# A change to a kernel

A Trainium2 kernel in raw Bass for eight cores. Each change is traced through the code before it is run; then its result is given, and at the end why.

## The inputs

From the reference program:

~~~python
kernel_name = 'mk_conv_seq_d4_conv_nhwc256_r4_e3513c'
~~~

The reference program's inputs, by name, type and shape, before any split over the cores:

~~~text
x: float32 [8, 56, 56, 64]
L0_conv_w_theta: float32 [64, 32]
L0_conv_b_theta: float32 [32]
L0_conv_w_phi: float32 [64, 32]
L0_conv_b_phi: float32 [32]
L0_conv_w_g: float32 [64, 32]
L0_conv_b_g: float32 [32]
L0_conv_w_out: float32 [32, 64]
L0_conv_b_out: float32 [64]
L1_conv_Wq: float32 [64, 64]
L1_conv_Wk: float32 [64, 64]
L1_conv_Wv1: float32 [64, 64]
L1_conv_Wv2: float32 [64, 64]
L1_conv_Wo: float32 [64, 64]
L1_conv_W1: float32 [64, 128]
L1_conv_b1: float32 [128]
L1_conv_W2: float32 [128, 64]
L1_conv_b2: float32 [64]
L1_conv_g_agg: float32 [64]
L1_conv_be_agg: float32 [64]
L1_conv_g_out: float32 [64]
L1_conv_be_out: float32 [64]
L2_conv_wqkv1: float32 [384, 64]
L2_conv_a1: float32 [1, 16]
L2_conv_g1: float32 [64]
L2_conv_b1: float32 [64]
L2_conv_wqkv2: float32 [384, 64]
L2_conv_a2: float32 [1, 16]
L2_conv_g2: float32 [64]
L2_conv_b2: float32 [64]
L2_conv_wqkv3: float32 [384, 64]
L2_conv_a3: float32 [1, 16]
L2_conv_g3: float32 [64]
L2_conv_b3: float32 [64]
L2_conv_wqkv4: float32 [384, 64]
L2_conv_a4: float32 [1, 16]
L2_conv_g4: float32 [64]
L2_conv_b4: float32 [64]
L2_conv_proj_w: float32 [64, 320]
L2_conv_proj_b: float32 [64]
L2_conv_gp: float32 [64]
L2_conv_bp: float32 [64]
L2_conv_edge_skel: int32 [2, 49]
L2_conv_edge_cay: int32 [2, 120]
L3_conv_w1: float32 [2, 8, 8, 8]
L3_conv_b1: float32 [2, 8, 8]
L3_conv_w2: float32 [2, 8, 8, 8]
L3_conv_b2: float32 [2, 8, 8]
~~~

## The kernel

This version passes the check below. Parts that the changes do not touch are left out, as marked.

~~~python
from contextlib import ExitStack
import numpy as np
import concourse.bass as bass
from concourse import mybir
F32 = mybir.dt.float32
BF16 = mybir.dt.bfloat16
ALU = mybir.AluOpType
ACT = mybir.ActivationFunctionType
AX = mybir.AxisListType
CORES = 8
B, H, W, C = 1, 56, 56, 64
N = H * W
P = 128
def on_chip(nc, ctx, signals, stage):
# ... lines 15 to 18 left out
    return buffer, semaphore, ctx.enter_context(nc.psum_tensor(f"{stage}_banks", [P, 8, 512], F32))
def shifted(ap, offset, dims):
    return bass.AP(ap.tensor, ap.offset + offset, [list(ap.ap[0])] + [list(d) for d in dims])
def wait_for(engine, signal, value):
    if value > 0:
        engine.wait_ge(signal, value)
X_FIRST = 8
X_PARTS = (2, 4)
def load_rows(queue, dst, x, first, rest):
    ROW, NT = 64, H // 2
    pixel = lambda u, t, rows, tiles: bass.AP(x.tensor, x.offset + (2 * t + u) * W * C, [[C, rows], [2 * W * C, tiles], [1, C]])
# ... lines 30 to 35 left out
def nonlocal_stage(nc, signals, x, w_both, w_g, w_out, identity, ident, tokens, later):
    D = w_both.shape[2]
    TT = 2 * W
    NT = N // TT
    ROW = 64
    NQ = 8 * W
    QC = N // NQ
    PER = NQ // TT
    KT = [P] * (N // P) + [N % P]
    NK = len(KT)
# ... lines 46 to 57 left out
    early = [("T", 0), ("T", 1), ("P", (THETA, 0)), ("P", (PHI, 0))]
    AHEAD = 2
    for c in range(1, QC):
        early += [("T", c + 1)] * (c + 1 < QC) + [("P", (PHI, c))] + [("A", (0, c - 1, t)) for t in range(PER)]
# ... lines 62 to 70 left out
    for c in range(QC):
        first = c * PAIRS
        if c + 1 < QC:
            beside[first + PAIRS - 2].append(("R", c + 1))
        if c + 2 < QC:
            beside[first + 2].append(("P", (THETA, c + 2)))
        beside[first + PAIRS].append(("Z", c))
        beside[min(first + PAIRS + 3, UNITS)].append(("Y", c))
    JOBS = early + [job for jobs in beside for job in jobs]
    AT = {job: n for n, job in enumerate(JOBS)}
    OWNER = {"T": "act", "P": "act", "G": "act", "A": "dve", "R": "act", "Z": "act", "Y": "dve"}
# ... lines 82 to 92 left out
    with ExitStack() as ctx:
# ... lines 94 to 102 left out
        part, nmax, left = sb("part", [TT, PER, QC]), sb("nmax", [TT, PER]), sb("left", [TT, 2, PER])
# ... lines 104 to 127 left out
        def _(pe):
# ... lines 129 to 133 left out
            def side_job(n):
# ... lines 135 to 138 left out
                if what == "T" and m == 0:
                    pe.wait_ge(ident_in, 16)
                    pe.wait_ge(x_first, 16 * X_PARTS[0])
                if what == "T" and m == X_FIRST // PER:
                    pe.wait_ge(x_rest, 16 * X_PARTS[1])
                if what == "T":
                    for k in range(PER):
                        mm = pe.transpose(bank[0:C, k * P:(k + 1) * P], x_in[:, m * PER + k, :], ident[:, :])
                if what == "P":
# ... lines 148 to 151 left out
                    pe.wait_ge(act_out, emptied(AT["T", c])[1])
                    mm = pe.matmul(bank[:, 0:NQ], w8[:, 4 * which:4 * which + 4, :].rearrange("p i d -> p (i d)"), xT[:, c * NQ:(c + 1) * NQ], start=True, stop=True)
                if what == "G":
                    tiles = G_PARTS[m]
                    pe.wait_ge(wg_in, 16)
                    pe.wait_ge(act_out, emptied(AT["T", min(2 * m + 1, QC - 1)])[1])
# ... lines 158 to 171 left out
                if what == "Y":
                    pe.wait_ge(y_ready, m + 1)
                    pe.wait_ge(act_out, emptied(AT["Z", m])[1])
# ... lines 175 to 177 left out
                if what == "Z":
# ... lines 179 to 181 left out
                    for k, (rows, tile) in enumerate(summed):
                        r = 32 * (k % 4)
                        mm = pe.matmul(bank[r:r + D, 0:NQ], ones[0:rows, :], tile, start=(k < 4), stop=(k + 4 >= len(summed)))
# ... lines 185 to 236 left out
            at = len(early)
            for n in range(UNITS + 1):
                jobs = list(range(at, at + len(beside[n])))
                at += len(jobs)
# ... lines 241 to 253 left out
        def _(act):
            act.dma_start(ident[:, :], identity).then_inc(ident_in, 16)
# ... lines 256 to 259 left out
            def side_job(n):
# ... lines 261 to 264 left out
                if what == "T":
                    act.activation(xT[0:C, m * NQ:(m + 1) * NQ].rearrange("p (r w) -> p r w", w=W),
                                   bank[0:C, :].rearrange("p (r w) -> p r w", w=ROW)[:, :, 0:W], ACT.Copy).then_inc(act_out, 1)
                if what == "P":
                    which, c = m
                    act.activation(projected[which][:, c * NQ:(c + 1) * NQ], bank[:, 0:NQ], ACT.Copy).then_inc(act_out, 1)
                if what == "R":
                    act.activation(less[:, m * NQ:(m + 1) * NQ], bank[0:LESS, 0:NQ], ACT.Copy).then_inc(act_out, 1)
                if what == "Z":
                    if m >= 2:
                        act.wait_ge(side_mm, AT["Y", m - 2] + 1)
                    act.activation(ysum[:, m % 2, :, 0:W], bank[:, 0:NQ].rearrange("p (r w) -> p r w", w=W), ACT.Copy).then_inc(act_out, 1)
                if what == "G":
                    full = [t for t in G_PARTS[m] if KT[t] == P]
                    ins = act.activation(g[:, full[0]:full[-1] + 1, :], bank[:, 0:len(full) * D].rearrange("p (m a) -> p m a", a=D), ACT.Copy)
                    if G_PARTS[m][-1] == NK - 1:
                        ins = act.activation(g[0:KT[-1], NK - 1, :], bank[0:KT[-1], len(full) * D:(len(full) + 1) * D], ACT.Copy)
                    ins.then_inc(act_out, 1)
            for n in range(len(early)):
                side_job(n)
            at = len(early)
            for n in range(UNITS + 1):
                if n < UNITS:
                    c, u = n // PAIRS, n % PAIRS
                    for m in pair(u):
                        i = tile_of(c, m)
                        act.wait_ge(score_mm, i + 1)
                        if i >= PROBS:
# ... lines 293 to 296 left out
                            else:
                                act.wait_ge(side_mm, AT["Z", cb] + 1)
                        act.activation(probs[0:KT[m], i % PROBS, :], ps[0:KT[m], S_BANKS[i % 4], 0:NQ], ACT.Exp).then_inc(probs_ready, 1)
                if n:
                    for _ in beside[n - 1]:
                        side_job(at)
                        at += 1
            for _ in beside[UNITS]:
                side_job(at)
                at += 1
        @block.vector
        def _(dve):
# ... lines 309 to 316 left out
            dve.tensor_copy(ident_b[:, :], ident[:, :]).then_inc(ident_b_made, 1)
            def side_job(n):
                what, m = JOBS[n]
                if what == "A":
                    c, kc, t = m
                    dve.wait_ge(side_mm, n + 1)
                    dve.tensor_reduce(part[:, t, kc:kc + 1], ps[0:TT, BANK[n], 0:NQ], AX.X, ALU.max).then_inc(dve_out, 1)
# ... lines 324 to 328 left out
            def maxima(c):
                STEPS = 5
                dve.tensor_reduce(nmax[:, :], part[:, :, :], AX.X, ALU.max, negate=True).then_inc(nmax_step, 1)
                rest = nmax[:, :]
                for n in range(PIECES):
                    dve.wait_ge(nmax_step, c * STEPS + 2 * n + 1)
                    ins = dve.tensor_copy(nmax_cols[:, :, :, n], rest.unsqueeze(2).broadcast_to([TT, PER, 2]))
                    if n == PIECES - 1:
                        ins.then_inc(nmax_ready, 1)
                        break
                    ins.then_inc(nmax_step, 1)
# ... lines 340 to 356 left out
            at = len(early)
            for n in range(UNITS + 1):
# ... lines 359 to 362 left out
                for _ in beside[n]:
                    side_job(at)
                    at += 1
        @block.gpsimd
        def _(pool):
# ... lines 368 to 370 left out
            for c in range(QC):
                to = added[:, c % 2, :]
                for m in range(1, ADDED):
                    pool.wait_ge(probs_ready, tile_of(c, m) + 1)
                    if m == 1 and c >= 2:
                        pool.wait_ge(side_mm, AT["Z", c - 2] + 1)
# ... lines 377 to 380 left out
                    pool.tensor_tensor(to, probs[:, tile_of(c, 0) % PROBS, :] if m == 1 else to, probs[:, tile_of(c, m) % PROBS, :], ALU.add).then_inc(adds_done, 1)
def triangle_stage(nc, signals, tokens, turned_or_nodes, k):
    HEADS, DK = 8, 8
    HH = HEADS // 2
    ROW = 64
    TT = 2 * ROW
    NT = H // 2
    CH = 8 * W
    NC = N // CH
    JP = 64
    PAD = JP * W
    GR = 4
    IIS = H // GR
    UI = 8
    NU = H // UI
# ... lines 396 to 402 left out
    FI = (8, IIS - 8)
# ... lines 404 to 407 left out
    DP = DK // 2
    DH = DK // 2
    PITCH = 2 * DK
    TL = 4
# ... lines 412 to 416 left out
    GROUPS = H // 4
# ... lines 418 to 420 left out
    GT = T2 // 2
# ... lines 422 to 424 left out
    ident, smask, wk, wq, wv, wo, w1, w2, b1c, rows, ones, evenodd = (k[n] for n in (
        "ident", "smask", "wk", "wq", "wv", "wo", "w1", "w2", "b1c", "rows", "ones", "evenodd"))
    with ExitStack() as ctx:
# ... lines 428 to 431 left out
        S = sb("S", [P, HH, JP, W])
# ... lines 433 to 435 left out
        E = area[:, 0:2 * TURNED].rearrange("p (b i l) -> p b i l", b=2, l=W)
        V1S = H * DP * PITCH
# ... lines 438 to 440 left out
        v1p, v2s = sb("v1p", [P, H, HH * DK]), sb("v2s", [P, HH, DK, W])
# ... lines 442 to 447 left out
        out_by = [ps[:, OUT_BANK + 2 * f:OUT_BANK + 2 * f + 2, 0:FI[f] * W].rearrange("p b (e x) -> p b e x", e=2) for f in range(2)]
        slot = lambda p: HH - 1 - p
        A = [S[:, slot(p), 0:IIS, :].rearrange("p j l -> p (j l)") for p in range(HH)]
# ... lines 451 to 453 left out
        yT = area[:, 0:H * ROW]
# ... lines 455 to 472 left out
        PREP = [("T", c) for c in range(NC)]
        for c in range(NC):
            PREP += [("K", c), ("Q", c)] + [("V", c // 2 - 1)] * (c % 2 == 0 and c > 0)
        FIRST_V = len(PREP)
        PREP += [("V", c) for c in range(3, NC)]
        BESIDE = {("max", 4): 3, ("max", 9): 4, ("exp", 4): 5, ("exp", 9): 6}
        PREP_BANK = [(V_BANKS + S_BANKS)[n % 8] if n < FIRST_V else V_BANKS[(n - FIRST_V) % 4] for n in range(len(PREP))]
        PREP_BY = {"T": lambda c: "act", "K": lambda c: K_BY[c], "Q": lambda c: "act" if K_BY[c] == "dve" else "dve", "V": lambda c: "act"}
# ... lines 481 to 516 left out
        def _(pe):
# ... lines 518 to 521 left out
            def prepare(n):
# ... lines 523 to 527 left out
                if what == "T":
                    for m in range(4):
                        mm = pe.transpose(pt[0:C, m * P:(m + 1) * P], x_t[:, 4 * c + m, :], ident[:, :])
                if what in "KQ":
                    if what == "K":
                        emptied(PREP_AT["T", c])
# ... lines 534 to 537 left out
                if what == "V":
# ... lines 539 to 558 left out
            for t in range(GROUPS):
# ... lines 560 to 562 left out
                if ("max", t) in BESIDE:
                    prepare(PREP_AT["V", BESIDE["max", t]])
            for t in range(GROUPS):
# ... lines 566 to 570 left out
                if ("exp", t) in BESIDE:
                    prepare(PREP_AT["V", BESIDE["exp", t]])
            def transposes(p, tls):
# ... lines 574 to 576 left out
                for tl in tls:
# ... lines 578 to 580 left out
                    for m in range(TL):
                        mm = pe.transpose(ps[0:JP, t_bank(p, tl), m * P:(m + 1) * P], shifted(S[:, slot(p), 0, :], TL * tl + m, [[W, JP]]), ident[:, :])
# ... lines 583 to 594 left out
            for p in range(HH):
# ... lines 596 to 598 left out
                for u in range(UNITS):
# ... lines 600 to 607 left out
                    for r in range(2):
                        bank, n, per = out_at(2 * ub + r)
                        for dp in range(DH // 2):
                            for g in range(GR):
                                d2 = dh * (DH // 2) + dp
                                at = DK + p % 2 * V1S + ((GR * (2 * ub + r) + g) * DP + d2) * PITCH - 2 * d2
                                mm = pe.matmul(ps[32 * g:32 * g + 2 * DK, bank, 0:2 * per * W].rearrange("p (e x) -> p e x", e=2)[:, :, n * W:(n + 1) * W],
                                               v1s_[:, at:at + 2 * DK], products[:, GR * r + g, 2 * dp:2 * dp + 2, :], start=(n == 0 and d2 == 0), stop=(n == per - 1 and d2 == DP - 1))
# ... lines 616 to 628 left out
            for n in range(4):
                if n % 2 == 0:
                    pe.wait_ge(wo_out, n + 2)
                for t in range(GT * n, GT * n + GT):
                    mm = pe.transpose(ps[0:TT, 2 + n, (t - GT * n) * C:(t - GT * n + 1) * C], yT[0:C, t * TT:(t + 1) * TT], ident[0:C, 0:C])
                mm.then_inc(y_mm, 1)
            def turn_h(c):
# ... lines 636 to 639 left out
                for t in range(*FT[c]):
                    m = t - FT[c][0]
                    mm = pe.transpose(ps[0:C, c % 2, m * TT:(m + 1) * TT], h1[:, t, :], ident[:, :])
# ... lines 643 to 661 left out
        def scaled_copy(engine, e, dst, src, scale):
            return engine.activation(dst, src, ACT.Copy, scale=scale) if e == "act" else engine.tensor_scalar(dst, src, scale, None, ALU.mult)
        def plain_copy(engine, e, dst, src):
            return engine.activation(dst, src, ACT.Copy) if e == "act" else engine.tensor_copy(dst, src)
        def keys_queries(engine, e, values_out=None):
            for n, (what, c) in enumerate(PREP[:FIRST_V]):
                pt, cols = ps[:, PREP_BANK[n], :], slice(c * CH, (c + 1) * CH)
                if what == "T" and e == "act":
                    engine.wait_ge(prep_mm, n + 1)
                    engine.activation(xT[0:C, cols].rearrange("p (r w) -> p r w", w=W), pt[0:C, :].rearrange("p (r w) -> p r w", w=ROW)[:, :, 0:W], ACT.Copy).then_inc(prep_act, 1)
                if what == "T" and e == "dve":
                    engine.wait_ge(prep_act, prepared(n)[1])
                    engine.tensor_copy(xT[C:2 * C, cols], xT[0:C, cols]).then_inc(x_twice, 1)
                if what == "V" and e == "act":
                    values_out(n)
                if what in "KQ" and PREP_BY[what](c) == e:
                    engine.wait_ge(prep_mm, n + 1)
                    if what == "K":
                        for m in range(HH):
                            ins = scaled_copy(engine, e, km[:, slot(m), cols], pt[:, 0:CH], smask[:, m:m + 1])
                    else:
                        ins = plain_copy(engine, e, qT[:, cols], pt[:, 0:CH])
                    ins.then_inc(prep_by[e], 1)
        def turns_out(engine, e, p, tl):
            engine.wait_ge(t_mm, p * NTL + tl + 1)
            for s in range(2):
                ins = plain_copy(engine, e, E[64 * s:64 * s + 64, p % 2, :, TL * tl:TL * tl + TL], ps[0:JP, t_bank(p, tl), :].rearrange("p (l s n) -> p s n l", l=TL, s=2)[:, s, 0:H, :])
            ins.then_inc(t_by[e], 1)
        @block.scalar
        def _(act):
            def values_out(n):
                c, pt = PREP[n][1], ps[:, PREP_BANK[n], :]
                act.wait_ge(prep_mm, n + 1)
                for s in range(2):
                    rows, cs = slice(64 * s, 64 * s + 64), slice(HH * DK * s, HH * DK * (s + 1))
                    act.activation(v1p[rows, 8 * c:8 * c + 8, :], pt[0:64, :].rearrange("p (i c) -> p i c", c=C)[:, :, cs], ACT.Copy)
                    ins = act.activation(v2s[rows, :, :, 8 * c:8 * c + 8].rearrange("p h d l -> p (h d) l"), pt[64:128, :].rearrange("p (l c) -> p c l", c=C)[:, cs, :], ACT.Copy)
                ins.then_inc(prep_act, 1)
            keys_queries(act, "act", values_out)
            for c in (3, 4):
                values_out(PREP_AT["V", c])
            for t in range(GROUPS):
                act.wait_ge(less_ready, t + 1)
                act.activation(S[:, :, 4 * t:4 * t + 4, :], S[:, :, 4 * t:4 * t + 4, :], ACT.Exp).then_inc(exp_done, 1)
                if ("exp", t) in BESIDE:
                    values_out(PREP_AT["V", BESIDE["exp", t]])
            def values_spread(p):
# ... lines 709 to 712 left out
                for s in range(2):
                    rows = slice(64 * s, 64 * s + 64)
                    ins = act.activation(shifted(v1s[p % 2][rows, :], s * DK, [[DP * PITCH, H], [PITCH, DP], [1, 2]]), v1p[rows, :, p * DK:p * DK + DK].rearrange("p i (d e) -> p i d e", e=2), ACT.Copy)
                ins.then_inc(v1s_done, 1)
            def values_near(p):
                if p:
                    act.wait_ge(dve_unit, p * OWNER.count("dve"))
                act.activation(v2_near, v2s[:, p, :, :], ACT.Copy).then_inc(v2_ready, 1)
# ... lines 721 to 725 left out
            def odd_only(p, f):
                act.wait_ge(used, p * UNITS + LAST_UNIT[f])
                act.activation(by_bank(A[p], f), out_by[f][:, :, 1, :], ACT.Copy, scale=evenodd[:, 1:2]).then_inc(odd_done, 1)
# ... lines 729 to 734 left out
            def zeros_round_wo():
                act.wait_ge(v1s_done, HH)
                act.activation(woz.rearrange("p g h c -> p (g h c)").rearrange("p (n q) -> p n q", q=P), ident[:, :].unsqueeze(1).broadcast_to([P, GR * HH * C // P, P]), ACT.Copy, scale=0.0).then_inc(woz_made, 1)
                act.wait_ge(woz_made, 1)
                for g in range(GR):
                    act.activation(woz[32 * g:32 * g + 32, g, :, :], wo[32 * g:32 * g + 32, :, :], ACT.Copy).then_inc(woz_made, 1)
# ... lines 741 to 757 left out
            for n in range(4):
                hf, gp = n // 2, n % 2
                act.wait_ge(wo_mm, n + 1)
                for m in range(2):
                    ins = act.activation(shifted(yT[0:C, :], (2 * gp + m + hf * (IIS // 2) * GR) * ROW, [[GR * ROW, IIS // 2], [1, W]]),
                                         ps[64 * m:64 * m + C, n % 2, 0:HC].rearrange("p (i l) -> p i l", l=W), ACT.Copy)
                ins.then_inc(wo_out, 1)
# ... lines 765 to 777 left out
            for h_ in range(2):
# ... lines 779 to 783 left out
                for c in cs:
                    a, b = FT[c]
                    act.wait_ge(hT_mm, c + 1)
                    act.activation(hT[0:C, a * TT:b * TT], ps[0:C, c % 2, 0:(b - a) * TT], ACT.Copy).then_inc(hT_out, 1)
# ... lines 788 to 793 left out
        def weighted(engine, p, u, values):
            ub, dh = u // 2, u % 2
            for at in buffer_before(p, u):
                engine.wait_ge(used, at)
            e = E[:, p % 2, UI * ub:UI * ub + UI, :].unsqueeze(2).broadcast_to([P, UI, DH, W])
            v = values[:, DH * dh:DH * dh + DH, :].unsqueeze(1).broadcast_to([P, UI, DH, W])
            return engine.tensor_tensor(buffer_of(p, u), e, v, ALU.mult)
        @block.gpsimd
        def _(pool):
            pool.memset(qT[:, N:PAD], 0.0).then_inc(pads_cleared, 1)
            pool.memset(S[:, :, H:JP, :], 0.0).then_inc(pads_cleared, 1)
# ... lines 805 to 814 left out
        def _(dve):
# ... lines 816 to 827 left out
            def less_maxima():
                dve.wait_ge(max_step, 2)
                for t in range(GROUPS):
                    dve.wait_ge(s_mm, t + 1)
                    to = S[:, :, 4 * t:4 * t + 4, :].rearrange("p h (b j) l -> p b j h l", b=2)
                    most = mx[:, 0, 0, :].rearrange("p (h l) -> p h l", h=HH).unsqueeze(1).unsqueeze(1).broadcast_to([P, 2, 2, HH, W])
                    dve.tensor_tensor(to, group(t).rearrange("p b j (h l) -> p b j h l", h=HH), most, ALU.subtract).then_inc(less_ready, 1)
# ... lines 835 to 840 left out
            def heads_out(p, f):
                n = 2 * p + f + 1
                even, to = out_by[f][:, :, 0, :], by_bank(A[p], f)
                dve.wait_ge(odd_done, n)
                dve.scalar_tensor_tensor(even, even, evenodd[:, 0:1], to, ALU.mult, ALU.add).then_inc(joined, 1)
                dve.wait_ge(joined, n)
                dve.wait_ge(rsum_done, n)
                dve.scalar_tensor_tensor(to, even, -1.0, by_bank(rsum[p], f), ALU.mult, ALU.mult).then_inc(half_done, 1)
# ... lines 849 to 871 left out
            def step(ins):
                nonlocal steps
                ins.then_inc(ln, 1)
                steps += 1
            def spread(src, dst, half_):
                ts = HALVES[half_]
                dve.wait_ge(ln, steps)
                step(dve.tensor_reduce(stat[:, 0, ts], src[:, ts, :], AX.X, ALU.add))
# ... lines 880 to 882 left out
                dve.tensor_tensor(dst[:, ts, :], src[:, ts, :], stat[:, 1, ts].unsqueeze(2).broadcast_to([P, T2, C]), ALU.add).then_inc(centred, 1)
# ... lines 884 to 889 left out
            def scaled(src, dst, gain, half_, n):
# ... lines 891 to 899 left out
                step(dve.tensor_tensor(src[:, ts, :], src[:, ts, :], stat[:, 3, ts].unsqueeze(2).broadcast_to([P, T2, C]), ALU.mult))
                dve.wait_ge(ln, steps)
                step(dve.tensor_tensor(src[:, ts, :], src[:, ts, :], rows[:, gain, :].unsqueeze(1).broadcast_to([P, T2, C]), ALU.mult))
                dve.wait_ge(ln, steps)
                return dve.tensor_tensor(dst, src[:, ts, :], rows[:, gain + 1, :].unsqueeze(1).broadcast_to([P, T2, C]), ALU.add)
            def added(dst, to, signal, n):
                ts = slice(GT * n, GT * n + GT)
                dve.wait_ge(signal, n + 1)
                step(dve.tensor_tensor(dst[:, ts, :], to[:, ts, :], ps[0:TT, 2 + n, 0:GT * C].rearrange("p (t c) -> p t c", c=C), ALU.add))
# ... lines 909 to 916 left out
            for half_, ts in enumerate(HALVES):
                dve.wait_ge(h_ready, half_ + 1)
                step(dve.tensor_tensor(t0[:, ts, :], h1[:, ts, :], rows[:, 0, :].unsqueeze(1).broadcast_to([P, T2, C]), ALU.add))
# ... lines 920 to 929 left out
def triangle_constants(nc, ctx, signals, a, nodes):
    DK, HH, GR = 8, 4, 4
    SCALE = 1.0 / float(DK) ** 0.5
    buffer = lambda name, shape: ctx.enter_context(nc.sbuf_tensor(f"tri_{name}", shape, F32))
    sem = lambda name: signals.enter_context(nc.semaphore(f"tri_{name}"))
    k = {"mask": buffer("mask", [P, 2 * HH]), "smask": buffer("smask", [P, HH]),
         "wo": buffer("wo", [P, HH, C]), "w2": buffer("w2", [2 * C, C]), "b1c": buffer("b1c", [P, 1]),
         "rows": buffer("rows", [P, 5, C]), "ones": buffer("ones", [P, 32]), "evenodd": buffer("evenodd", [P, 2])}
# ... lines 938 to 944 left out
    def load(queue):
# ... lines 946 to 949 left out
        for n in range(2):
            plain += [(k["wk"][0:C, n * C:(n + 1) * C], w("Wk")), (k["wq"][C:2 * C, n * C:(n + 1) * C], w("Wq"))]
            plain.append((k["wv"][n * C:(n + 1) * C, 0:C], w(("Wv1", "Wv2")[n])))
        for g in range(GR):
            for s in range(2):
                r = 32 * g + DK * s
                plain.append((k["wo"][r:r + DK, :, :], w("Wo")[s * HH * DK:(s + 1) * HH * DK, :].rearrange("(p d) c -> d p c", d=DK)))
        for n_, name in enumerate(("b2", "g_agg", "be_agg", "g_out", "be_out")):
            for r in ((0, P),) if n_ < 3 else ((0, W), (64, W)):
                plain.append((k["rows"][r[0]:r[0] + r[1], n_, :], w(name).unsqueeze(0).broadcast_to([r[1], C])))
        for dst, src in plain:
            queue.dma_start(dst, src).then_inc(loaded, 16)
        assert len(plain) == LOADS
        queue.wait_ge(loaded, 16 * LOADS)
    def clear(pool):
        for n, (dst, value) in enumerate(((k["mask"][:, :], 0.0), (wide[:, :, :], 0.0), (k["rows"][:, :, :], 0.0), (k["wo"][:, :, :], 0.0), (nodes, 0.0))):
# ... lines 966 to 978 left out
def graph_stage(nc, signals, nodes, tokens, ident, k_):
    L = 4
    HEADS, DH = 8, 8
    EPS = 1e-5
    STREAMS = 2
    T2 = H // 2 // STREAMS
    ES = k_["edges"]
    E = [ES[l % 2] for l in range(L)]
    TJ = [512 // (2 * e) for e in ES]
    NJ = [-(-T2 // TJ[l % 2]) for l in range(L)]
    NS = [(n + 3) // 4 for n in NJ]
    CW = [TJ[l % 2] * 2 * E[l] for l in range(L)]
    CMAX = max(CW)
    GT = 7
# ... lines 993 to 1005 left out
    for l in range(L):
        jobs = []
        for s_ in range(NS[l]):
            for t0 in range(0, TJ[l % 2], 2):
                nt = min(2, TJ[l % 2] - t0)
                nq = sum((4 * s_ + q) * TJ[l % 2] + t0 < T2 for q in range(4))
                jobs.append((s_, t0, nt, nq))
        TURNS.append(jobs)
    NTURN = [len(jobs) for jobs in TURNS]
# ... lines 1015 to 1018 left out
    with ExitStack() as ctx:
        sb, sem, ps = on_chip(nc, ctx, signals, "gat")
        wqk_, wvp_, wlast, ablk, rows, half, one, gat, scat = (k_[n] for n in ("wqk", "wvp", "wlast", "ablk", "rows", "half", "one", "gather", "scatter"))
# ... lines 1022 to 1052 left out
        def _(pe):
# ... lines 1054 to 1058 left out
            def turn(l, k, scored):
                wait(sig_done, l * STREAMS)
                for j in range(NT_):
                    if j:
                        wait(s_sub, scored)
                    for m in range(min(4, PAIRS - 4 * j)):
                        pair = X[:, k, 2 * (4 * j + m):2 * (4 * j + m) + 2, :].rearrange("p t c -> p (t c)")
                        mm = pe.transpose(ps[:, TURN_BANKS[j], m * P:(m + 1) * P], pair, ident[:, :])
                    mm.then_inc(turn_mm, 1)
            def turn_scores(l, k):
                turned, sbase = before(NTURN, l, k), before(NS, l, k)
                for j, (s_, t0, nt, nq) in enumerate(TURNS[l]):
                    wait(s_exp, sbase + s_ + 1)
                    if j:
                        wait(st_out, turned + j)
# ... lines 1074 to 1076 left out
                    for m in range(2 * nt):
                        mm = pe.transpose(ps[0:E[l], 7, m * P:(m + 1) * P], se[:, k, s_, (2 * t0 + m) * E[l]:(2 * t0 + m + 1) * E[l]], ident[:, :])
                    mm.then_inc(st_mm, 1)
            def front(l, k):
# ... lines 1081 to 1118 left out
                if l == 0 and k == 0:
                    wait(cleared, NCLEAR)
                    pe.matmul(ps[:, 6, :], ident[:, :], msg[:, :, :, :].rearrange("p b t c -> p (b t c)")[:, 0:512], start=True, stop=True).then_inc(spare_rows_zero, 1)
                scored = max((NJ[l] - 7) // 4 + 1, 0)
                turn(l, k, sbase + scored)
# ... lines 1124 to 1140 left out
            def back(l, k):
# ... lines 1142 to 1144 left out
                turned = before(NTURN, l, k)
                if k:
                    turn_scores(l, k)
                wait(st_out, turned + NTURN[l])
# ... lines 1149 to 1173 left out
            for k in range(STREAMS):
                wait(x_new, (L - 1) * STREAMS + k + 1)
                turn(L, k, SJ)
# ... lines 1177 to 1185 left out
        def _(act):
            act.wait_ge(cleared, NCLEAR)
            act.preload_act_table_set("natural_log_exp_and_others")
            def nodes_by_channels(l, k):
                for j in range(NT_):
                    act.wait_ge(turn_mm, xt_base(l, k) + j + 1)
                    act.activation(xT[:, k, 4 * j:min(4 * j + 4, PAIRS), :], ps[:, TURN_BANKS[j % len(TURN_BANKS)], 0:P * min(4, PAIRS - 4 * j)].rearrange("p (m n) -> p m n", n=P), ACT.Copy).then_inc(xT_out, 1)
            def scores_by_edge(l, k):
                g = l % 2
                lk = l * STREAMS + k
                turned = before(NTURN, l, k)
                for j, (s_, t0, nt, nq) in enumerate(TURNS[l]):
                    act.wait_ge(st_mm, turned + j + 1)
                    act.activation(shifted(sT[0:E[l], k, 0, 0, :], (4 * s_ * TJ[g] + t0) * 16, [[8, 2 * nt], [TJ[g] * 16, nq], [1, HEADS]]),
                                   ps[0:E[l], 7, 0:2 * nt * P].rearrange("p (m g h) -> p m g h", g=4, h=32)[:, :, 0:nq, 0:HEADS], ACT.Copy).then_inc(st_out, 1)
            def front(l, k):
# ... lines 1202 to 1229 left out
                for j in range(NP_):
                    act.wait_ge(acc_done, (l * STREAMS + k) * NP_ + j + 1)
                    act.activation(v2[:, k, 2 * j:2 * j + 2, :], ps[:, Z_BANKS[j % ZB], 0:384].rearrange("p (m n) -> p m n", n=192)[:, :, 2 * C:3 * C], ACT.Copy).then_inc(v2_out, 1)
# ... lines 1233 to 1257 left out
        def _(pool):
            def row(n):
                return rows[:, n, :].unsqueeze(1).broadcast_to([P, T2, C])
# ... lines 1261 to 1275 left out
        def _(dve):
# ... lines 1277 to 1345 left out
            def step(ins):
                nonlocal steps
                ins.then_inc(ln, 1)
# ... lines 1349 to 1361 left out
            def last_norm_end(k):
# ... lines 1363 to 1365 left out
                for n, op in ((2 * L + 1, ALU.mult), (2 * L + 2, ALU.add)):
                    step(dve.tensor_tensor(yn[:, k, :, :], yn[:, k, :, :], rows[:, n, :].unsqueeze(1).broadcast_to([P, T2, C]), op))
            def back(l, k):
# ... lines 1369 to 1382 left out
                def sums_out(gr):
                    dve.wait_ge(agg_mm, lk * 2 * NG + 2 * gr + 2)
                    r = rs[:, GT * HEADS * gr:GT * HEADS * (gr + 1)].unsqueeze(2).broadcast_to([P, GT * HEADS, DH])
                    ins = dve.tensor_tensor(y[:, GT * gr:GT * gr + GT, :].rearrange("p t (h d) -> p (t h) d", d=DH),
                                            ps[:, 4 + gr % 2, 0:GT * C].rearrange("p (n d) -> p n d", d=DH), r, ALU.mult)
                    ins.then_inc(agg_done, 1)
# ... lines 1389 to 1415 left out
            for k in range(STREAMS):
# ... lines 1417 to 1423 left out
                dve.tensor_tensor(y[:, :, :], acc[:, k, :, :], rows[:, 2 * L, :].unsqueeze(1).broadcast_to([P, T2, C]), ALU.add).then_inc(ln, 1)
# ... lines 1425 to 1431 left out
def graph_constants(nc, ctx, signals, a):
    L, BETA, J = 4, 0.8, W + 7
    T2 = H // 4
    edges = (a["L2_conv_edge_skel"], a["L2_conv_edge_cay"])
    ES = [e.shape[1] for e in edges]
    buffer = lambda name, shape, dt=F32: ctx.enter_context(nc.sbuf_tensor(f"gat_{name}", shape, dt))
    sem = lambda name: signals.enter_context(nc.semaphore(f"gat_{name}"))
    k = {"edges": ES, "wqk": buffer("wqk", [P, L, P]), "wvp": buffer("wvp", [P, L, 2, 3 * C]), "wlast": buffer("wlast", [P, 2, C]), "ablk": buffer("ablk", [P, L, 32]), "rows": buffer("rows", [P, 2 * L + 3, C]),
# ... lines 1440 to 1443 left out
    def later(ctx):
        buffer = lambda name, shape, dt=F32: ctx.enter_context(nc.sbuf_tensor(f"gat_{name}", shape, dt))
# ... lines 1446 to 1449 left out
        def load(queue):
# ... lines 1451 to 1455 left out
            for g, e in enumerate(edges):
                plain.append((ecol_i[0:ES[g], g:g + 1], e[0, :].unsqueeze(1)))
                plain += [(ends[g][d][:, :], e[d:d + 1, :].broadcast_to([P, ES[g]])) for d in range(2)]
            names = [f"L2_conv_{x}{l}" for l in (1, 2, 3, 4) for x in "gb"] + ["L2_conv_proj_b", "L2_conv_gp", "L2_conv_bp"]
            plain += [(k["rows"][:, n, :], a[name].unsqueeze(0).broadcast_to([P, C])) for n, name in enumerate(names)]
            assert len(plain) == LOADS
            for dst, src in plain:
                queue.dma_start(dst, src).then_inc(loaded, 16)
            queue.wait_ge(loaded, 16 * LOADS)
        def clear(pool):
            flat = [(k["wvp"][:, :, :, :], 0.0), (k["wlast"][:, :, :], 0.0), (ecol_i[:, :], 0), (k["half"][:, :], -0.5), (k["one"][:, :], 1.0), (k["scatter"][:, :, :], 0.0)]
            flat += [(k["gather"][g][d][:, :], 0.0) for g in range(2) for d in range(2)]
            for n, (dst, value) in enumerate(flat):
                pool.memset(dst, value).then_inc(cleared, 1)
                pool.wait_ge(cleared, n + 1)
        def make(dve):
            dve.wait_ge(loaded, 16 * LOADS)
            dve.wait_ge(cleared, CLEARED)
            steps = 0
            def step(ins):
                nonlocal steps
                ins.then_inc(chained, 1)
                steps += 1
                dve.wait_ge(chained, steps)
            for g in range(2):
                for d in range(2):
                    e = erow[:, g, d, 0:ES[g]]
                    step(dve.tensor_scalar(neg[:, 0:ES[g]], ends[g][d][:, :], 0.0, float(J), ALU.is_lt, ALU.mult))
                    step(dve.tensor_tensor(e, neg[:, 0:ES[g]], ends[g][d][:, :], ALU.add))
                    for u in range(2):
                        dve.tensor_scalar(k["gather"][g][d][64 * u:64 * u + 64, u * ES[g]:(u + 1) * ES[g]], e[64 * u:64 * u + 64, :], rowj[64 * u:64 * u + 64, 0:1], None, ALU.is_equal)
            step(dve.tensor_scalar(neg[:, 0:2], ecol_i[:, :], 0.0, float(J), ALU.is_lt, ALU.mult))
            step(dve.tensor_tensor(ecol[:, :], neg[:, 0:2], ecol_i[:, :], ALU.add))
            for g in range(2):
                dve.tensor_scalar(k["scatter"][0:ES[g], g, :], iota[0:ES[g], :], ecol[0:ES[g], g:g + 1], None, ALU.is_equal)
            for l in range(L):
                dve.tensor_scalar(k["ablk"][:, l, :], hmask[:, :], acol[:, l:l + 1], None, ALU.mult)
            dve.tensor_scalar(k["wvp"][:, :, :, 0:C], k["wvp"][:, :, :, 0:C], 1.0 - BETA, None, ALU.mult)
            dve.tensor_scalar(k["wvp"][:, :, :, 2 * C:3 * C], k["wvp"][:, :, :, 2 * C:3 * C], BETA, None, ALU.mult)
# ... lines 1495 to 1501 stand in the diff
    sem = lambda name: signals.enter_context(nc.semaphore(f"fft_{name}"))
    k = {"tab": buffer("tab", [P, sum(n for _, n in DFT_PARTS)]), "w": [buffer("w1", [P, D]), buffer("w2", [P, D])], "b": [buffer("b1", [P, 1]), buffer("b2", [P, 1])]}
    loaded, cleared = sem("loaded"), sem("rows_cleared")
    LOADS = 5
    def later(tokens):
        def load(queue):
            for dst, src in ((k["tab"], "dft"), (k["w"][0], "fourier_w1"), (k["w"][1], "fourier_w2"), (k["b"][0], "fourier_b1"), (k["b"][1], "fourier_b2")):
                queue.dma_start(dst[:, :], a[src]).then_inc(loaded, 16)
            queue.wait_ge(loaded, 16 * LOADS)
        def clear(pool):
            pool.memset(tokens[:, H // 2:, :], 0.0).then_inc(cleared, 1)
            pool.wait_ge(cleared, 1)
        def make(dve):
            dve.wait_ge(loaded, 16 * LOADS)
            for w in k["w"]:
                dve.tensor_scalar(w[C:D, 0:C], w[C:D, 0:C], -1.0, None, ALU.mult)
        return load, clear, make
    return k, later
def fourier_stage(nc, signals, x, ident, k, out):
    LAMBDA = 0.01
    T, ROW = 32, 64
    FREQ = KW * KH
    HALF = [FREQ // 2, FREQ - FREQ // 2]
    KWS = [17, KW - 17]
    LO, HI = 0, 64
# ... lines 1527 to 1538 stand in the diff
    for name, n in DFT_PARTS:
        TAB[name], o = slice(o, o + n), o + n
    tab, wd, bd = k["tab"], k["w"], k["b"]
    with ExitStack() as ctx:
        sb, sem, ps = on_chip(nc, ctx, signals, "fft")
        Z = sb("Z", [P, C, KW])
        S = sb("S", [P, KW, KH])
        S1 = sb("S1", [P, FREQ])
        S2 = sb("S2", [P, KW, KH])
        clip = sb("clip", [P, 2, HALF[1]])
        turned = sb("turned", [P, KW, C])
        V = sb("V", [P, C, H])
        Y = sb("Y", [P, H // 2, C])
        cleared, mm_done, stored = sem("cleared"), sem("mm_done"), sem("stored")
        out_by = {e: sem(f"{e}_out") for e in ("act", "dve")}
        clipped, shrunk = sem("clipped"), sem("shrunk")
        block = ctx.enter_context(nc.Block())
        tabs = lambda name, rows=slice(0, P): tab[rows, TAB[name]]
        @block.sync
        def _(sp):
            image = out[0].rearrange("(t u) w c -> u w t c", u=2)
            for j in range(LAST):
                sp.wait_ge(out_by["dve"], copied("dve", FIRST["back_w"] + j + 1))
                for u in range(2):
                    ts = slice(GT * j, GT * j + GT)
                    sp.dma_start(image[u, :, ts, :], Y[ROW * u:ROW * u + W, ts, :]).then_inc(stored, 16)
            sp.wait_ge(stored, 16 * 2 * LAST)
        @block.tensor
        def _(pe):
            def bank(name, j):
                job = FIRST[name] + j
                if job >= BANKS:
                    for e in OWNERS[job - BANKS]:
                        pe.wait_ge(out_by[e], copied(e, job - BANKS + 1))
                return ps[:, job % BANKS, :]
            def done(name):
# ... lines 1575 to 1587 stand in the diff
                at = bank("along_h", j)
                for m in range(KWS[j]):
                    for lo, part in ((LO, "h_real"), (HI, "h_imag")):
                        mm = pe.matmul(at[lo:lo + C, m * KH:(m + 1) * KH], Z[:, :, KWS[0] * j + m], tabs(part), start=True, stop=True)
                mm.then_inc(mm_done, 1)
            for name, before, src, w in (("dense1", "along_h", S[:, :, :].rearrange("p a b -> p (a b)"), wd[0]), ("dense2", "dense1", S1[:, :], wd[1])):
                done(before)
                for j in range(2):
# ... lines 1596 to 1614 stand in the diff
                at = bank("back_w", j)
                for u in range(2):
# ... lines 1617 to 1642 stand in the diff
                    v = S2[:, :, :].rearrange("p a b -> p (a b)")[:, cols]
                    c = clip[:, j, 0:HALF[j]]
                    engine.tensor_scalar(v, at[:, 0:HALF[j]], bd[1][:, 0:1], None, ALU.add).then_inc(out_by[e], 1)
                    engine.wait_ge(out_by[e], copied(e, job + 1))
                    engine.tensor_scalar(c, v, LAMBDA, -LAMBDA, ALU.min, ALU.max).then_inc(clipped, 1)
                    engine.wait_ge(clipped, j + 1)
                    engine.tensor_tensor(v, v, c, ALU.subtract).then_inc(shrunk, 1)
                if name == "back_w":
                    ts = slice(GT * j, GT * j + GT)
                    engine.tensor_tensor(Y[:, ts, :].rearrange("p t c -> p c t"), at[:, 0:C * GT].rearrange("p (c t) -> p c t", t=GT),
# ... lines 1653 to 1662 stand in the diff
            pool.wait_ge(cleared, 1)
            pool.memset(V[:, :, :], 0.0).then_inc(cleared, 1)
def dft_tables():
    kw, kh = np.arange(KW), np.arange(H - KH, H)
    h_in = np.concatenate([np.arange(u, H, 2) for u in range(2)])
    def wave(rows, cols):
        turn = 2.0 * np.pi * (np.outer(rows, cols) % W) / W
        s = np.sin(turn)
        return np.cos(turn) / np.sqrt(W), np.where(np.abs(s) < 1e-12, 0.0, s) / np.sqrt(W)
    def by_32(m):
        padded = np.zeros((64, m.shape[1]))
        padded[0:H // 2], padded[32:32 + H // 2] = m[0:H // 2], m[H // 2:]
        return padded
# ... lines 1676 to 1683 stand in the diff
        for first, parts in ((0, upper), (64, lower)):
            m = parts[name]
            table[first:first + m.shape[0], at:at + m.shape[1]] = m
        at += n
    return table
def conv_sequence(nc, a, out):
    with ExitStack() as signals, ExitStack() as ctx:
        buffer = lambda name, shape: ctx.enter_context(nc.sbuf_tensor(name, shape, F32))
        ident = buffer("ident", [P, P])
        tokens = buffer("tokens", [P, 32, C])
        nodes = buffer("nodes", [P, 2 * C * H // 2])
        tri, *tri_later = triangle_constants(nc, ctx, signals, a, nodes[:, :])
        gat, gat_later = graph_constants(nc, ctx, signals, a)
        fft, fft_later = fourier_constants(nc, ctx, signals, a)
        rows = tokens[:, 0:H // 2, :]
        def later(ctx):
            loads, clears, makes = zip(tri_later, gat_later(ctx), fft_later(tokens))
            def each(fs):
                def all_of(engine):
                    for f in fs:
                        f(engine)
                return all_of
            return each(loads), each(clears), each(makes)
        nonlocal_stage(nc, signals, a["x"], a["nonlocal_w_both"], a["nonlocal_w_g"], a["nonlocal_w_out"], a["identity"], ident, rows, later)
        triangle_stage(nc, signals, rows, nodes[:, :], {**tri, "ident": ident})
        graph_stage(nc, signals, nodes[:, :], rows, ident, gat)
        fourier_stage(nc, signals, tokens, ident, fft, out)
def laid_out(inputs):
    a = {k: np.ascontiguousarray(v) for k, v in inputs.items()}
    w = {k: a.pop("L0_conv_" + k) for k in ("w_theta", "b_theta", "w_phi", "b_phi", "w_g", "b_g", "w_out", "b_out")}
    with_bias = lambda k: np.concatenate([w["w_" + k], w["b_" + k][None]], 0)
    a["nonlocal_w_both"] = np.stack([with_bias(k) for k in ("theta", "phi") for _ in range(4)], 1)
    a["nonlocal_w_g"] = with_bias("g")
    a["nonlocal_w_out"] = np.zeros((P, 2, C + 1), np.float32)
    for r in range(0, P, 32):
        a["nonlocal_w_out"][r:r + 32, 0, 0:C] = w["w_out"]
        a["nonlocal_w_out"][r, 1, 0:C], a["nonlocal_w_out"][r, 1, C] = w["b_out"], 1.0
    proj = a.pop("L2_conv_proj_w")
    wqk, wvp, acols = [], [], []
    for l in range(4):
        w = a.pop(f"L2_conv_wqkv{l + 1}").reshape(8, 48, C)
        q, k, v1, v2 = (w[:, s].reshape(-1, C) for s in (slice(0, 16), slice(16, 32), slice(32, 40), slice(40, 48)))
        wqk.append(np.concatenate([q.T, k.T], 0))
        wvp.append(np.concatenate([v1.T, proj[:, C * l:C * (l + 1)].T, v2.T], 1))
        acols.append(np.tile(a.pop(f"L2_conv_a{l + 1}")[0], 8))
    wvp.append(np.concatenate([proj[:, 4 * C:].T, np.zeros((C, 2 * C), np.float32)], 1))
    a["graph_wqk"], a["graph_wvp"], a["graph_a"] = np.stack(wqk), np.stack(wvp), np.stack(acols, 1)
    for n in (1, 2):
        w = a.pop(f"L3_conv_w{n}")
        m = np.zeros((2, 8, 8, 2, 8, 8), np.float32)
# ... lines 1734 to 1739 left out
    a["identity"] = np.eye(P, dtype=np.float32)
    a["row_of"] = (np.arange(P) % 64).astype(np.float32)[:, None]
    a["iota_row"] = np.tile(np.arange(64, dtype=np.float32), (P, 1))
    a["head_mask"] = np.kron(np.eye(8, dtype=np.float32), np.ones((8, 1), np.float32))
    a["even_odd"] = np.tile(np.eye(2, dtype=np.float32), (P // 2, 1))
    a["head_mask16"] = np.kron(np.eye(8, 32, dtype=np.float32), np.ones((16, 1), np.float32))
    return a
def kernel(**inputs):
# ... lines 1748 to 1750 left out
    x = np.ascontiguousarray(inputs["x"])
    arrays, args = {}, {}
    for name, v in laid_out(inputs).items():
        v = np.ascontiguousarray(v[0:1] if name == "x" else v)
        arrays[f"in_{name}_dram"] = v
        args[name] = nc.dram_tensor(f"in_{name}_dram", v.shape, mybir.dt.from_np(v.dtype), kind="ExternalInput").ap()
    out = nc.dram_tensor("out_0_dram", (B, H, W, C), F32, kind="ExternalOutput").ap()
    conv_sequence(nc, args, out)
    r = _run(nc, [{**arrays, "in_x_dram": x[core:core + 1]} for core in range(CORES)], core_ids=list(range(CORES)))
    return np.concatenate([r.results[core]["out_0_dram"] for core in range(CORES)], axis=0)
~~~

## The check

Each version is built for the chip and then run in the instruction-level simulator with its race detector on. The run must end, and the outputs must be finite and agree with the reference within bounds. A version can fail by a data race, a semaphore race, a deadlock, NaN or inf, wrong values, a read of memory that it has not written, or a refusal by the build. The simulator fills memory that was never written with NaN and refuses most reads of bytes that still belong to an earlier tile.

## Change 1, to the kernel above

~~~diff
--- before.py
+++ after.py
@@ -1495,7 +1495,7 @@
         return load, clear, make
     return k, later
 KW, KH = W // 2 + 1, H // 2 + 1
-DFT_PARTS = [("w_real", KW), ("w_imag", KW), ("h_real", KH), ("h_imag", KH), ("back_h_real", H), ("back_h_imag", H), ("back_w", 64)]
+DFT_PARTS = [("w", 2 * KW), ("h_real", KH), ("h_imag", KH), ("back_h", 2 * H), ("back_w", 64)]
 def fourier_constants(nc, ctx, signals, a):
     D = 2 * C
     buffer = lambda name, shape: ctx.enter_context(nc.sbuf_tensor(f"fft_{name}", shape, F32))
@@ -1527,12 +1527,13 @@
     BANKS = 8
     GT = 7
     LAST = H // 2 // GT
-    STAGE = [("along_w", 4), ("along_h", 2), ("dense1", 2), ("dense2", 2), ("turn", 4), ("back_h", 8), ("back_w", LAST)]
+    W_C, TURN_KW, BACK_C = 8, 4, 16
+    STAGE = [("along_w", C // W_C), ("along_h", 2), ("dense1", 2), ("dense2", 2), ("turn", -(-KW // TURN_KW)), ("back_h", C // BACK_C), ("back_w", LAST)]
     FIRST, OWNERS = {}, []
     for name, n in STAGE:
         FIRST[name] = len(OWNERS)
         for j in range(n):
-            OWNERS.append({"dense1": ("act",), "dense2": ("dve",), "back_w": ("dve",), "along_h": (("act", "dve")[j % 2],)}.get(name, ("act", "dve")))
+            OWNERS.append({"dense1": ("act",), "dense2": ("dve",), "back_w": ("dve",)}.get(name, (("act", "dve")[j % 2],)))
     def copied(e, job):
         return sum(e in who for who in OWNERS[:job])
     o, TAB = 0, {}
@@ -1575,13 +1576,12 @@
                 for e in ("act", "dve"):
                     if copied(e, FIRST[name] + dict(STAGE)[name]):
                         pe.wait_ge(out_by[e], copied(e, FIRST[name] + dict(STAGE)[name]))
-            for j in range(4):
+            for j in range(C // W_C):
                 at = bank("along_w", j)
-                for m in range(16):
+                for m in range(W_C):
                     for u in range(2):
                         rows = slice(ROW * u, ROW * u + W)
-                        for lo, part in ((LO, "w_real"), (HI, "w_imag")):
-                            mm = pe.matmul(at[lo + T * u:lo + T * u + T, m * KW:(m + 1) * KW], x[rows, :, 16 * j + m], tabs(part, rows), start=True, stop=True)
+                        mm = pe.matmul(at[T * u:T * u + T, m * 2 * KW:(m + 1) * 2 * KW], x[rows, :, W_C * j + m], tabs("w", rows), start=True, stop=True)
                 mm.then_inc(mm_done, 1)
             done("along_w")
             for j in range(2):
@@ -1596,19 +1596,19 @@
                     cols = slice(HALF[0] * j, HALF[0] * j + HALF[j])
                     pe.matmul(bank(name, j)[:, 0:HALF[j]], w[:, :], src[:, cols], start=True, stop=True).then_inc(mm_done, 1)
             pe.wait_ge(shrunk, 2)
-            for j in range(4):
+            for j in range(dict(STAGE)["turn"]):
                 at = bank("turn", j)
-                for kw in range(8 * j, min(8 * j + 8, KW)):
-                    for lo in (LO, HI):
-                        mm = pe.matmul(at[lo:lo + KH, (kw - 8 * j) * C:(kw - 8 * j + 1) * C], S2[lo:lo + C, kw, :], ident[lo:lo + C, lo:lo + C], start=True, stop=True)
+                for kw in range(TURN_KW * j, min(TURN_KW * j + TURN_KW, KW)):
+                    m = kw - TURN_KW * j
+                    mm = pe.transpose(at[0:KH, m * P:(m + 1) * P], S2[:, kw, :], ident[:, :])
                 mm.then_inc(mm_done, 1)
             done("turn")
             pe.wait_ge(cleared, 2)
-            for j in range(8):
+            for j in range(C // BACK_C):
                 at = bank("back_h", j)
-                for m in range(8):
-                    for lo, part in ((LO, "back_h_real"), (HI, "back_h_imag")):
-                        mm = pe.matmul(at[lo:lo + KW, m * H:(m + 1) * H], turned[:, :, 8 * j + m], tabs(part), start=True, stop=True)
+                for m in range(BACK_C // 4):
+                    for g in range(4):
+                        mm = pe.matmul(at[T * g:T * g + KW, m * 2 * H:(m + 1) * 2 * H], turned[:, :, BACK_C * j + 4 * m + g], tabs("back_h"), start=True, stop=True)
                 mm.then_inc(mm_done, 1)
             done("back_h")
             for j in range(LAST):
@@ -1617,26 +1617,36 @@
                     t = H // 2 * u + GT * j
                     mm = pe.matmul(at[ROW * u:ROW * u + ROW, 0:C * GT], tabs("back_w"), V[:, :, t:t + GT], start=True, stop=True)
                 mm.then_inc(mm_done, 1)
-        def copies(engine, e, copy):
+        def copies(engine, e, copied_to):
+            copy = lambda to, src: copied_to(to, src).then_inc(out_by[e], 1)
             for name, j in [(name, j) for name, count in STAGE for j in range(count)]:
                 job = FIRST[name] + j
                 if e not in OWNERS[job]:
                     continue
                 engine.wait_ge(mm_done, job + 1)
                 at = ps[:, job % BANKS, :]
-                lo = LO if e == "act" else HI
+                parts = ((LO, 0), (HI, 1))
                 cols = slice(HALF[0] * j, HALF[0] * j + HALF[j % 2])
                 if name == "along_w":
-                    copy(Z[lo:lo + 2 * T, 16 * j:16 * j + 16, :], at[lo:lo + 2 * T, 0:16 * KW].rearrange("p (c n) -> p c n", n=KW))
+                    for lo, part in parts:
+                        ins = copied_to(Z[lo:lo + 2 * T, W_C * j:W_C * j + W_C, :], at[0:2 * T, 0:W_C * 2 * KW].rearrange("p (c r n) -> p c r n", r=2, n=KW)[:, :, part, :])
+                    ins.then_inc(out_by[e], 1)
                 if name == "along_h":
                     copy(S[:, KWS[0] * j:KWS[0] * j + KWS[j], :], at[:, 0:KWS[j] * KH].rearrange("p (a b) -> p a b", b=KH))
                 if name == "turn":
-                    m = min(8, KW - 8 * j)
-                    if j == 0:
+                    m = min(TURN_KW, KW - TURN_KW * j)
+                    if j < 2:
                         engine.wait_ge(cleared, 2)
-                    copy(turned[lo:lo + KH, 8 * j:8 * j + m, :], at[lo:lo + KH, 0:m * C].rearrange("p (a b) -> p a b", b=C))
+                    for lo, part in parts:
+                        ins = copied_to(turned[lo:lo + KH, TURN_KW * j:TURN_KW * j + m, :], at[0:KH, 0:m * P].rearrange("p (n r c) -> p n r c", r=2, c=C)[:, :, part, :])
+                    ins.then_inc(out_by[e], 1)
                 if name == "back_h":
-                    copy(V[lo:lo + KW, 8 * j:8 * j + 8, :], at[lo:lo + KW, 0:8 * H].rearrange("p (a b) -> p a b", b=H))
+                    m = BACK_C // 4
+                    for g in range(4):
+                        c = BACK_C * j + g
+                        for lo, part in parts:
+                            ins = copied_to(V[lo:lo + KW, c:c + BACK_C - 3:4, :], at[T * g:T * g + KW, 0:m * 2 * H].rearrange("p (a r h) -> p a r h", r=2, h=H)[:, :, part, :])
+                    ins.then_inc(out_by[e], 1)
                 if name == "dense1":
                     engine.activation(S1[:, cols], at[:, 0:HALF[j]], ACT.Relu, bias=bd[0][:, 0:1]).then_inc(out_by[e], 1)
                 if name == "dense2":
@@ -1653,10 +1663,10 @@
                                          x[:, ts, :].rearrange("p t c -> p c t"), ALU.add).then_inc(out_by[e], 1)
         @block.scalar
         def _(act):
-            copies(act, "act", lambda to, src: act.activation(to, src, ACT.Copy).then_inc(out_by["act"], 1))
+            copies(act, "act", lambda to, src: act.activation(to, src, ACT.Copy))
         @block.vector
         def _(dve):
-            copies(dve, "dve", lambda to, src: dve.tensor_copy(to, src).then_inc(out_by["dve"], 1))
+            copies(dve, "dve", lambda to, src: dve.tensor_copy(to, src))
         @block.gpsimd
         def _(pool):
             pool.memset(turned[:, :, :], 0.0).then_inc(cleared, 1)
@@ -1676,8 +1686,9 @@
     c1, s1 = wave(np.arange(W), kw)
     c2, s2 = wave(h_in, kh)
     both = np.where((kw == 0) | (kw == W // 2), 1.0, 2.0)[:, None]
-    upper = {"w_real": c1, "w_imag": -s1, "h_real": by_32(c2), "h_imag": by_32(-s2), "back_h_real": c2.T, "back_h_imag": s2.T, "back_w": both * c1.T}
-    lower = {"w_real": c1, "w_imag": -s1, "h_real": by_32(s2), "h_imag": by_32(c2), "back_h_real": -s2.T, "back_h_imag": c2.T, "back_w": -both * s1.T}
+    w = np.concatenate([c1, -s1], 1)
+    upper = {"w": w, "h_real": by_32(c2), "h_imag": by_32(-s2), "back_h": np.concatenate([c2.T, s2.T], 1), "back_w": both * c1.T}
+    lower = {"w": w, "h_real": by_32(s2), "h_imag": by_32(c2), "back_h": np.concatenate([-s2.T, c2.T], 1), "back_w": -both * s1.T}
     table = np.zeros((P, sum(n for _, n in DFT_PARTS)), np.float32)
     at = 0
     for name, n in DFT_PARTS:
~~~

### Trace

1. The diff in order.
- `DFT_PARTS`: `w_real`/`w_imag` become `w` (2*KW), and `back_h_real`/`back_h_imag` become `back_h` (2*H).
- `STAGE`/`OWNERS`: new job counts, and one owner per job, alternating by j.
- PE `along_w`: 8 channels per bank, one matmul for real and imaginary parts.
- PE `turn`: `pe.transpose` of all 128 rows, 4 kw per bank.
- PE `back_h`: 16 channels per bank over four partition groups.
- `copies`: takes a plain copy; two or eight copies per job, with the increment on the last; Z, turned and V are the destinations.
- The act/dve lambdas lose `then_inc`.
- `dft_tables`: concatenated tables.

2. Table layout. KW = KH = 29. The old width is 4*29 + 2*56 + 64 = 292. The new width is 58 + 29 + 29 + 112 + 64 = 292, so the buffer and its DMA keep their shape. `w = np.concatenate([c1, -s1], 1)` is [56, 58], placed at rows 0..55 and 64..119. `back_h` is [29, 112] at rows 0..28 and 64..92, zero elsewhere. The remaining names `h_real`, `h_imag` and `back_w` still exist in both dictionaries, and every `tabs(...)` call uses a present name.

3. Job numbering. The counts are 8, 2, 2, 2, -(-29//4) = 8, 4, 4, so 30 jobs in all. FIRST is along_w 0, along_h 8, dense1 10, dense2 12, turn 14, back_h 22, back_w 26. Each job gives `mm_done` one increment: along_w, along_h, turn, back_h and back_w once per j, and dense once per matmul. A copier waits `mm_done >= job + 1`, up to 30, which is exactly what PE gives.

4. `out_by` counts. After along_w: act 4, dve 4. After along_h: 5, 5. After dense1: act 7. After dense2: dve 7. After turn: 11, 11. After back_h: 13, 13. After back_w: dve 17. The dense2 job increments `out_by` only on its first `tensor_scalar`; the later two use `clipped` and `shrunk`. Along_w, turn and back_h increment only through `ins.then_inc(out_by[e], 1)`, and along_h through `copy`. Does any job increment twice? `copied_to` no longer has an increment and `copy` adds one, so each job gives one. `done("turn")` waits 11 and 11; `done("back_h")` 13 and 13; sync waits 14..17. All are reached.

5. Does an increment on only the last copy cover the earlier ones? The Trainium skill's "PSUM — Partial Sum Buffer" says ScalarE and VectorE queues are strict FIFO, but its VectorE page warns that this does not protect a same-engine read of fresh data. Here no copy reads another copy's output; the consumer is PE. The question is only whether the last one's completion includes the earlier ones. `values_out` and `turns_out` increment on the last of several copies on ACT and DVE and are accepted by the same race detector. The eight copies of a back_h job run on one engine and one bank in the same way.

6. Bank reuse. `bank` waits for the owner of job-8. Job 8 (bank 0) waits act >= 1. Job 14 (bank 6) waits for job 6, act: `copied("act", 7)` = 4. Job 21 (bank 5) waits for job 13, dve: 7, after dense2's read of the bank. Job 22 (bank 6) waits for job 14, act: 8. Job 29 waits for job 21, dve: 11. Each bank now has one reader per job, so ACT and DVE do not share a bank within a job; the jobs they hold at one time lie in different banks until the wait releases one. No bank conflict appears.

7. along_w by hand. For j=0, m=0, u=0: out `at[0:32, 0:58]`, stationary x[0:56, :, 0] (K=56, M=32), moving tab[0:56, 0:58]. For u=1: out `at[32:64, 0:58]` from rows 64..119. The last m=7 ends at column 464, within 512. The two row tiles write quadrants 0 and 1, never the same bank × quadrant, which is the collision the PSUM page describes. `start=True` clears bits only, and nothing accumulates. For j=7 the channels are 56..63.

8. The copy of along_w reads `at[0:64, 0:464]` as (c 8, r 2, n 29) and takes part 0 to Z[0:64], part 1 to Z[64:128]. All of it was written. Z therefore has real rows 32u+t and imaginary rows 64+32u+t, the layout that `h_real`/`h_imag` with `by_32` expect. A move from partitions 0..63 to 64..127 has the same form as `turns_out`. Tokens 28..31 come from x's cleared rows, as previously. `done("along_w")` covers both owners before Z is read.

9. turn. For j=0, m=0: `pe.transpose(at[0:29, 0:128], S2[:, 0, :], ident)`. Input is [128, 29], output [29, 128], identity 128×128: the form already used for `x_in`. m=3 ends at 512. For j=7 only kw=28 runs, writing 0:128, and the copy reads `0:m * P` with m=1. S2 is protected by `wait_ge(shrunk, 2)`. Column r*64+c holds part r, channel c, and "(n r c)" reads it so. turned[0:29] receives the real and turned[64:93] the imaginary part. The data are fp32, so the 1- or 2-byte pairing rule for transposes does not apply.

10. Clearing. Could DVE write turned before Pool's memset? Its first turn job is j=1, ACT's is j=0, and `if j < 2` makes both wait `cleared` 2. That also covers V for both engines later. Rows 29..63 and 93..127 of turned stay zero, so K=128 reads are defined.

11. back_h. For j=0, m=0, g=3: out `at[96:125, 0:112]`, stationary `turned[:, :, 3]`, M=29. Starts 0/32/64/96 are legal column tiles, as the triangle stage's `ps[32 * g:...]` outputs also use. m=3 ends at 448. The last channel is 48+12+3 = 63. Column sums give c2·re − s2·im in 0..55 and s2·re + c2·im in 56..111, equal to the old pair.

12. The copy back: `V[lo:lo+29, c:c+13:4, :]`. For j=0, g=0 the indices are 0, 4, 8, 12, matching channels 4m+g. For j=3, g=3, c=51 with stop 64: 51, 55, 59, 63, in bounds. The source "(a r h)" with a=4 gives [29, 4, 56], the same shape. Partition ranges at[96:125] to V[0:29] or V[64:93] start on quadrants and stay within 32 rows. Source is PSUM, destination SBUF, fp32: legal for ACT and DVE. Whether AP indexing takes a step is not visible in the printed lines; the text describes NumPy-like indexing and an AP carries a step per dimension, so it is the remaining uncertainty.

13. back_w reads V[:, :, t:t+7] after `done("back_h")`. Real rows 0..28 and imaginary rows 64..92 meet `back_w`'s upper and lower parts, and other rows are zero from the memset. Y and output are unaffected.

14. Weighing. Counts, banks, layouts and tables agree, and no fault was found. The riskiest access is the strided V write fed from partition groups 0..124, closed by the range `c:c + BACK_C - 3:4` matching `BACK_C * j + 4 * m + g`, with `done("back_h")` ordering its reader. The forecast is a pass, with a small chance of a build refusal over the stepped slice.

Verdict before the run: it passes the check (chance of passing: 90 in 100).

### Result

The version passed the check. It also gave the right result on a Trainium2 chip.

## Why change 1 passed

A near version failed with a data race:

~~~text
PsumBankConflict: PSUM bank conflict (core 0): Activation READ(fft_banks) and the earlier DVE READ(fft_banks) both use PSUM bank 0, partitions 0-31, and nothing orders them: the earlier instruction is DVE instruction #839 and engine Activation is only synchronized with DVE instructions through #838.
Prior Instruction I-9121 : DVE TensorCopy wait:S[fft_mm_done]>=1 out=[dt.float32@fft_Z_set+118784:[[1856, 64], [1, 232]]] in=[dt.float32@fft_banks_set+29:[[4096, 64], [58, 8], [1, 29]]]  update:S[fft_dve_out]++1
[cut]
~~~

From that version to this one:

~~~diff
--- before.py
+++ after.py
@@ -1534,5 +1534,5 @@
         FIRST[name] = len(OWNERS)
         for j in range(n):
-            OWNERS.append({"dense1": ("act",), "dense2": ("dve",), "back_w": ("dve",), "along_h": (("act", "dve")[j % 2],)}.get(name, ("act", "dve")))
+            OWNERS.append({"dense1": ("act",), "dense2": ("dve",), "back_w": ("dve",)}.get(name, (("act", "dve")[j % 2],)))
     def copied(e, job):
         return sum(e in who for who in OWNERS[:job])
@@ -1626,20 +1626,25 @@
                 engine.wait_ge(mm_done, job + 1)
                 at = ps[:, job % BANKS, :]
-                lo, part = (LO, 0) if e == "act" else (HI, 1)
+                parts = ((LO, 0), (HI, 1))
                 cols = slice(HALF[0] * j, HALF[0] * j + HALF[j % 2])
                 if name == "along_w":
-                    copy(Z[lo:lo + 2 * T, W_C * j:W_C * j + W_C, :], at[0:2 * T, 0:W_C * 2 * KW].rearrange("p (c r n) -> p c r n", r=2, n=KW)[:, :, part, :])
+                    for lo, part in parts:
+                        ins = copied_to(Z[lo:lo + 2 * T, W_C * j:W_C * j + W_C, :], at[0:2 * T, 0:W_C * 2 * KW].rearrange("p (c r n) -> p c r n", r=2, n=KW)[:, :, part, :])
+                    ins.then_inc(out_by[e], 1)
                 if name == "along_h":
                     copy(S[:, KWS[0] * j:KWS[0] * j + KWS[j], :], at[:, 0:KWS[j] * KH].rearrange("p (a b) -> p a b", b=KH))
                 if name == "turn":
                     m = min(TURN_KW, KW - TURN_KW * j)
-                    if j == 0:
+                    if j < 2:
                         engine.wait_ge(cleared, 2)
-                    copy(turned[lo:lo + KH, TURN_KW * j:TURN_KW * j + m, :], at[0:KH, 0:m * P].rearrange("p (n r c) -> p n r c", r=2, c=C)[:, :, part, :])
+                    for lo, part in parts:
+                        ins = copied_to(turned[lo:lo + KH, TURN_KW * j:TURN_KW * j + m, :], at[0:KH, 0:m * P].rearrange("p (n r c) -> p n r c", r=2, c=C)[:, :, part, :])
+                    ins.then_inc(out_by[e], 1)
                 if name == "back_h":
                     m = BACK_C // 4
                     for g in range(4):
                         c = BACK_C * j + g
-                        ins = copied_to(V[lo:lo + KW, c:c + BACK_C - 3:4, :], at[T * g:T * g + KW, 0:m * 2 * H].rearrange("p (a r h) -> p a r h", r=2, h=H)[:, :, part, :])
+                        for lo, part in parts:
+                            ins = copied_to(V[lo:lo + KW, c:c + BACK_C - 3:4, :], at[T * g:T * g + KW, 0:m * 2 * H].rearrange("p (a r h) -> p a r h", r=2, h=H)[:, :, part, :])
                     ins.then_inc(out_by[e], 1)
                 if name == "dense1":
~~~

The place most easily broken is the bank that holds real and imaginary parts together. After this change `along_w`, `turn` and `back_h` put both parts in the same partitions, `at[0:2 * T, ...]` for `along_w`, so two copiers of one job would meet in one bank. The line that prevents it is `(("act", "dve")[j % 2],)` in `OWNERS`: one engine per job takes both parts through `for lo, part in parts:`.

The near version kept `("act", "dve")` as owners with `lo, part = (LO, 0) if e == "act" else (HI, 1)`. Both engines waited for `mm_done` 1 and read bank 0. The message shows the DVE half: input offset +29, 64 partitions, the imaginary columns of Z's upper half. The Activation read it names is likely the part-0 copy of that job; its instruction is not printed. Nothing orders the two. The rule, in the PSUM page and the message alike, is that two engines may not use one bank × quadrant at once, two reads included.

The kernel before the change also had two owners for `along_w`, but ACT read from `LO` = 0 and DVE from `HI` = 64, 64 partitions each, hence different quadrants.

Single ownership also sends `turn` job 1 to DVE first, so `if j < 2` is needed. With `j == 0` alone under the new owners, DVE would skip the `cleared` wait; not run.

The trace in hindsight. The forecast was right. Step 6 decided it: "Each bank now has one reader per job", and step 10 closed the `cleared` wait. The counts in step 6 hold on a recount: jobs 0, 2, 4 and 6 give `copied("act", 7)` = 4, and job 21 reuses bank 5 after job 13, which is dense2 j=1. Step 12 left the stepped slice open; the build accepted it. Step 5 rested on an analogy, and the run accepts increments on the last copy.

To carry over. When a layout change moves two parts of a PSUM result into the same partitions, check which engines read that bank and quadrant: readers formerly separated by quadrant need one owner, different banks or a wait, and a new owner may need its own first-write waits, as DVE did for `turned` here.
